# A change to a kernel

A Trainium2 kernel in raw Bass. Each change is traced through the code before it is run; then its result is given, and at the end why.

## The inputs

From the reference program:

~~~python
kernel_name = 'mk_perceiver_d2_seqx_r4_be23e5'
~~~

The reference program's inputs, by name, type and shape:

~~~text
x: float32 [32, 32, 256]
ctx_1024: float32 [32, 257, 256]
L0_xattn_w_q: float32 [256, 256]
L0_xattn_w_k: float32 [256, 256]
L0_xattn_w_v: float32 [256, 256]
L0_xattn_w_o: float32 [256, 256]
L0_xattn_b_o: float32 [256]
L0_attn_norm_w: float32 [256]
L0_attn_W_in: float32 [1024, 256]
L0_attn_conv_w: float32 [512, 1, 4]
L0_attn_conv_b: float32 [512]
L0_attn_W_x: float32 [192, 512]
L0_attn_W_dt: float32 [512, 64]
L0_attn_b_dt: float32 [512]
L0_attn_A_log: float32 [512, 64]
L0_attn_Dp: float32 [512]
L0_attn_W_out: float32 [256, 512]
L0_ffn_g1: float32 [256]
L0_ffn_g2: float32 [256]
L0_ffn_Wq: float32 [256, 256]
L0_ffn_Wkc: float32 [64, 256]
L0_ffn_Wvc: float32 [64, 256]
L0_ffn_Wo: float32 [256, 256]
L0_ffn_Wr: float32 [8, 256]
L0_ffn_expert_bias: float32 [8]
L0_ffn_sW1: float32 [256, 256]
L0_ffn_sW2: float32 [256, 256]
L0_ffn_sW3: float32 [256, 256]
L0_ffn_eW1: float32 [8, 256, 256]
L0_ffn_eW2: float32 [8, 256, 256]
L0_ffn_eW3: float32 [8, 256, 256]
L1_attn_Wq: float32 [256, 256]
L1_attn_Wk: float32 [256, 256]
L1_attn_Wv: float32 [256, 256]
L1_attn_conv_q: float32 [256, 4]
L1_attn_conv_k: float32 [256, 4]
L1_attn_conv_v: float32 [256, 4]
L1_attn_W_init: float32 [1, 16, 16, 16]
L1_attn_ln_gamma: float32 [16]
L1_attn_ln_beta: float32 [16]
L1_attn_Wg: float32 [256, 256]
L1_attn_Wo: float32 [256, 256]
L1_ffn_gate_w: float32 [256, 8]
L1_ffn_gate_b: float32 [8]
L1_ffn_w1: float32 [8, 256, 512]
L1_ffn_b1: float32 [8, 512]
L1_ffn_w2: float32 [8, 512, 256]
L1_ffn_b2: float32 [8, 256]
~~~

## The kernel

This version passes the check below. Parts that the changes do not touch are left out, as marked.

~~~python
from contextlib import ExitStack
import concourse.bass as bass
import numpy as np
from concourse import mybir
ALU = mybir.AluOpType
ACT = mybir.ActivationFunctionType
AX = mybir.AxisListType
F32 = mybir.dt.float32
BF16 = mybir.dt.bfloat16
U32 = mybir.dt.uint32
P = 128
B = 32
L = 32
T = B * L
D = 256
DC = D // P
HALF = 512
NH = T // HALF
TT = T // P
SK = 257
XH = 16
DK = D // XH
# ... lines 23 to 29 left out
BIG = 1e30
# ... lines 31 to 50 left out
class Sems:
    def __init__(self, nc, ctx, first):
        self.nc, self.ctx, self.made, self.base = nc, ctx, {}, {}
        self.count = {}
        for stage, n, means in NORMS:
            if stage >= first:
                for kind, events in (("in", 1), ("mean", means), ("xc", means), ("sq", NH), ("var", NH), ("sd", NH), ("rec", NH), ("bc", NH),
                                     ("out", NH if means else NH * DC)):
                    self.add(f"{n}_{kind}", f"norm_{kind}", events)
        for stage, n, groups, a, d in DENSE:
            if stage >= first:
                for kind, events in (("mm", groups), ("ev_a", a), ("ev_d", d)):
                    self.add(f"{n}_{kind}", f"dense_{kind}", events)
        for stage, shared, n, events in SHARED:
            if stage >= first:
                self.add(n, shared, events)
    def add(self, name, shared, events):
# ... lines 68 to 75 left out
    def at(self, name, n):
        return self[name], self.base.get(name, (name, 0))[1] + n
class Chain:
    def __init__(self, eng, sem):
        self.eng, self.sem, self.n = eng, sem, 0
    def link(self, ins):
        self.n += 1
        ins.then_inc(self.sem, 1)
        self.eng.wait_ge(self.sem, self.n)
    def step(self, ins):
        self.n += 1
        ins.then_inc(self.sem, 1)
    def sync(self):
        self.eng.wait_ge(self.sem, self.n)
def build(nc, A, out, first=0, last=5):
    ctx = ExitStack()
    with ctx:
        S = Sems(nc, ctx, first)
        ar = ctx.enter_context(nc.sbuf_tensor("arena", [P, 51 * 1024], F32))
        ps = ctx.enter_context(nc.psum_tensor("ps", [P, 8, HALF], F32))
        dist = nc.dram_tensor("dist", (3, T, 87), F32, kind="Internal").ap()
        def view(off, *shape):
            n = int(np.prod(shape))
            v = ar[:, off:off + n]
            if len(shape) == 1:
                return v
            names = "abcd"[:len(shape)]
            return v.rearrange(f"p ({' '.join(names)}) -> p {' '.join(names)}", **dict(zip(names, shape)))
        def bview(off, *shape):
            n = int(np.prod(shape))
            v = ar[:, off:off + (n + 1) // 2].bitcast(BF16)
            if len(shape) == 1:
                return v
            names = "abcd"[:len(shape)]
            return v.rearrange(f"p ({' '.join(names)}) -> p {' '.join(names)}", **dict(zip(names, shape)))
# ... lines 111 to 113 left out
        EXTRA = 46 * K + 64
# ... lines 115 to 119 left out
        identb = bview(CONST + 428, P)
# ... lines 121 to 125 left out
        def load(sp, name, *pairs, shared=None):
            if shared:
                S.add(name, shared, 16 * len(pairs))
# ... lines 129 to 133 left out
        def dense_pe(pe, name, groups, owners, banks):
            nb = len(banks)
            for g, (rows, pairs) in enumerate(groups):
# ... lines 137 to 139 left out
                for k, (lhsT, rhs) in enumerate(pairs):
# ... lines 141 to 166 left out
        def norm_act(act, name, src, sq, eps_n, rms=False):
# ... lines 168 to 174 left out
            for h in range(NH):
                act.wait_ge(*S.at(f"{name}_var", h + 1))
                nc.scalar.activation(n_sd[:, 4 * h:4 * h + 4], ps[:, h, 4 * h:4 * h + 4], ACT.Sqrt,
                                     bias=eps[:, eps_n:eps_n + 1]).then_inc(S[f"{name}_sd"], 1)
        def norm_dve(ch, name, src, xc, dst, rms=False, gain=None):
            dve = ch.eng
            if not rms:
                for h in range(NH):
                    dve.wait_ge(*S.at(f"{name}_mean", h + 1))
                    sl = slice(h * HALF, (h + 1) * HALF)
                    nc.vector.tensor_tensor(xc[:, :, sl], src[:, :, sl],
                                            ps[:, h:h + 1, :].broadcast_to([P, DC, HALF]),
                                            ALU.subtract).then_inc(S[f"{name}_xc"], 1)
# ... lines 188 to 191 left out
            for h in range(NH):
                dve.wait_ge(*S.at(f"{name}_bc", h + 1))
                sl = slice(h * HALF, (h + 1) * HALF)
# ... lines 195 to 204 left out
        x0 = dict(
            wq=view(20 * K, DC, D), wk=view(20 * K + 512, DC, D), wv=view(21 * K, DC, D), wo=view(21 * K + 512, DC, D),
            bo=view(22 * K, DC),
            slope=bview(22 * K + 16, 4, P), pos=bview(22 * K + 16 + 256, SK + 1),
# ... lines 209 to 214 left out
            plast=view(12 * K, 4, B), pick=view(12 * K + 128, 2, P), own=view(12 * K + 384, L),
# ... lines 216 to 227 left out
        def x_loads(sp):
            load(sp, "ld_x", (x0["wq"], A["L0_xattn_w_q"]), (x0["wk"], A["L0_xattn_w_k"]),
                 (x0["wv"], A["L0_xattn_w_v"]), (x0["wo"], A["L0_xattn_w_o"]), (x0["bo"], A["L0_xattn_b_o"]), (x0["cl"], A["ctx_lastT"]),
                 *((x0["slope32"][r:r + 6], A["c_slope"]) for r in (0, 64)), *((x0["pos32"][r:r + 6], A["c_pos"]) for r in (0, 64)),
                 (x0["pick"], A["c_pick"]), (x0["own"], A["c_own"]), shared="loads")
# ... lines 233 to 240 left out
        def x_pe(pe):
# ... lines 242 to 269 left out
            def scores(b, j):
# ... lines 271 to 274 left out
                for c in range(DC):
                    for k in range(2):
                        g, r = 2 * c + k, slice(64 * k, 64 * k + 64)
                        nc.tensor.matmul(ps[:, g, 0:SK], x0["qb"][j][r, g * P:(g + 1) * P], x0["kT"][j][r, c, :],
                                         start=True, stop=False)
                    for k in range(2):
                        g, r = 2 * c + k, slice(64 * k, 64 * k + 6)
# ... lines 282 to 329 left out
        def x_act(act):
            act.wait_ge(*S.at("ld_const", dma_n["ld_const"]))
            norm_act(act, "xn", Xn, Xo, 0)
            def keys(b, j):
                act.wait_ge(*S.at("x_k", b + 1))
                nc.scalar.copy(x0["kT"][j], ps[:, 4:6, 0:SK]).then_inc(S["x_kev"], 1)
            def exps(b, j):
                act.wait_ge(*S.at("x_max", b + 1))
                for g in range(4):
                    nc.scalar.activation(x0["p"][j][:, g, :], ps[:, g, 0:SK], ACT.Exp,
                                         bias=x0["st"][j][:, 0, g:g + 1],
                                         accum_out=x0["st"][j][:, 1, g:g + 1]).then_inc(S["x_exp"], 1)
            def turned(b):
                act.wait_ge(*S.at("x_pt", 2 * b + 1))
                act.wait_ge(*S.at("x_or", b + 1))
                nc.scalar.copy(x0["pT"][:, 0, :], ps[:, 4, :]).then_inc(S["x_pt0ev"], 1)
            keys(0, 0)
            exps(0, 0)
            with act.Fori(0, B // 2 - 1) as i:
                b = 2 * i
                keys(b + 1, 1)
                turned(b)
                exps(b + 1, 1)
                keys(b + 2, 0)
                turned(b + 1)
                exps(b + 2, 0)
            keys(B - 1, 1)
            turned(B - 2)
            exps(B - 1, 1)
            turned(B - 1)
        def x_dve(ch):
# ... lines 361 to 370 left out
            ch.link(nc.vector.tensor_reduce(x0["par"], hmask.rearrange("p (a i) -> p i a", i=2), AX.X, ALU.add))
            nc.vector.tensor_copy(x0["vl"].rearrange("p c b -> p (c b)"), ps[:, 0, 0:DC * B]).then_inc(S["x_vlast"], 1)
            for r in (slice(0, 6), slice(64, 70)):
# ... lines 374 to 387 left out
            def outs(b):
# ... lines 389 to 395 left out
                nc.vector.scalar_tensor_tensor(out=Xo[:, :, bass.ds(b * L, L)], in0=two[:, :, 0, :], scalar=x0["par"][:, 0:1],
                                               in1=om, op0=ALU.mult, op1=ALU.add).then_inc(S["x_or"], 1)
# ... lines 398 to 416 left out
            for g in range(4):
                nc.vector.tensor_tensor(x0["spread"][:, g], x0["plast"][:, g, :].unsqueeze(2).broadcast_to([P, B, L]),
                                        x0["own"].unsqueeze(1).broadcast_to([P, B, L]), ALU.mult).then_inc(S["x_spread"], 1)
            outs(B - 1)
            dve.wait_ge(*S.at("x_vlast", 1))
            for g in range(4):
                c, h = g // 2, g % 2
                dve.wait_ge(*S.at("x_last", g + 1))
                ch.link(nc.vector.tensor_tensor(
# ... lines 426 to 428 left out
                nc.vector.tensor_tensor(half(Xo, c, h), half(Xo, c, h), half(x0["last"], c, h),
                                        ALU.add).then_inc(S["x_whole"], 1)
            for g in range(4):
                m, h = g // 2, g % 2
                dve.wait_ge(*S.at("xw_mm", g + 1))
                ch.link(nc.vector.scalar_tensor_tensor(out=half(xT, m, h), in0=ps[:, g, :], scalar=x0["bo"][:, m:m + 1],
                                                       in1=half(xT, m, h), op0=ALU.add, op1=ALU.add))
# ... lines 436 to 479 left out
        m_diag = view(EXTRA, IC, KW, P)
# ... lines 481 to 484 left out
        TAIL = EXTRA + 2048
# ... lines 486 to 506 left out
        def m_load(sp):
# ... lines 508 to 513 left out
            with nc.allow_non_contiguous_dma(reason="the bias as one row"):
# ... lines 515 to 580 left out
        def m_pe(pe):
# ... lines 582 to 587 left out
            def product(bank, rows, pairs, done):
                for k, (lhsT, rhs) in enumerate(pairs):
# ... lines 590 to 647 left out
            def spread(n, weights, g, t, u):
# ... lines 649 to 651 left out
                for jj in range(2):
                    r = slice(32 * (2 * u + jj), 32 * (2 * u + jj) + 32)
# ... lines 654 to 704 left out
        def m_act(act):
            act.wait_ge(*S.at("ld_m0", dma_n["ld_m0"]))
            for c in range(IC):
                for j in range(KW):
                    nc.scalar.activation(m_diag[:, c, j, :], ident, ACT.Copy,
                                         scale=m_cw[:, c, j:j + 1]).then_inc(S["m_taps"], 1)
# ... lines 711 to 716 left out
            for h in range(NH):
                for c in range(IC):
                    g = IC * h + c
                    act.wait_ge(*S.at("mc_mm", g + 1))
                    nc.scalar.activation(half(m_u, c, h), ps[:, g, :], ACT.Silu,
                                         bias=m_cb1[:, c:c + 1]).then_inc(S["mc_ev_a"], 1)
                act.wait_ge(*S.at("m_dtmm", h + 1))
                nc.scalar.copy(m_dt[0:64, h * HALF:(h + 1) * HALF], ps[0:64, IC * h, :]).then_inc(S["m_dtev"], 1)
                act.wait_ge(*S.at("m_cmm", h + 1))
                per = PAIRS // NH
                for s in range(SEQS):
                    r = slice(NS * s, NS * s + NS)
                    nc.scalar.copy(m_C[r, h * per * L * SEQS:(h + 1) * per * L * SEQS]
# ... lines 730 to 732 left out
                nc.scalar.copy(m_Btok[:, 4 * h:4 * h + 4].rearrange("p q n -> p (q n)"),
# ... lines 734 to 740 left out
                nc.scalar.activation(m_e[:, 4 * h:4 * h + 4], m_e[:, 4 * h:4 * h + 4], ACT.Exp, scale=-1.0).then_inc(S["m_e"], 1)
# ... lines 742 to 746 left out
            nc.scalar.copy(m_EA, ps[:, 3, :]).then_inc(S["m_eaev"], 1)
            def decay(g, t, u):
                act.wait_ge(*S.at("m_use", fill_x(g, t, u) + 1))
                nc.scalar.activation(m_xa[:, u, t % 2], m_xa[:, u, t % 2], ACT.Exp, scale=-1.0).then_inc(S["m_dec"], 1)
            def keep(n):
                v = n // YB
                act.wait_ge(*S.at("m_y", n + 1))
                if v >= 2 and n % YB == 0:
                    act.wait_ge(*S.at(f"m_yk{v % 2}", 32 * (v // 2)))
                nc.scalar.copy(m_ys[:, v % 2, n % YB, :], ps[:, 6 + n % 2, :]).then_inc(S["m_yev"], 1)
            for g in range(GROUPS):
                for t in range(L):
# ... lines 759 to 761 left out
                    if L * g + t >= 2:
                        keep(L * g + t - 2)
            for n in range(L * GROUPS - 2, L * GROUPS):
                keep(n)
        LOG1P = (1.0, -0.49999982118, 0.33332559466, -0.24987269938, 0.19890744985, -0.16105680168,
                 0.12418411672, -0.08244141191, 0.04147793353, -0.01340739243, 0.00203021383)
        def m_dve(ch):
# ... lines 769 to 778 left out
            ch.link(nc.vector.tensor_reduce(two, ident.rearrange("p (j r) -> p r j", r=32)[:, 0:SEQS, :], AX.X, ALU.add))
            nc.vector.tensor_copy(m_sel, two.unsqueeze(2).broadcast_to([P, SEQS, NS])).then_inc(S["m_selok"], 1)
            for h in range(NH):
                e, p = (v[:, 4 * h:4 * h + 4] for v in (m_e, m_p))
                dve.wait_ge(*S.at("m_e", h + 1))
                ch.link(nc.vector.tensor_scalar(p, e, LOG1P[-1], None, ALU.mult))
                for k in range(len(LOG1P) - 2, 0, -1):
                    ch.link(nc.vector.scalar_tensor_tensor(out=p, in0=p, scalar=LOG1P[k], in1=e,
                                                           op0=ALU.add, op1=ALU.mult))
                nc.vector.scalar_tensor_tensor(out=p, in0=p, scalar=LOG1P[0], in1=e,
                                               op0=ALU.add, op1=ALU.mult).then_inc(S["m_log"], 1)
# ... lines 790 to 801 left out
            def state(g, t, u):
# ... lines 803 to 810 left out
                nc.vector.tensor_tensor(m_h[:, u, t % 2], m_xa[:, u, t % 2], ps[:, ring(n):ring(n) + 2, :],
                                        ALU.add).then_inc(S["m_use"], 1)
# ... lines 813 to 819 left out
            for h in range(NH):
                for c in range(IC):
                    dve.wait_ge(*S.at("m_yT", IC * h + c + 1))
                    nc.vector.scalar_tensor_tensor(out=half(m_yg, c, h), in0=half(m_u, c, h),
                                                   scalar=m_dp[:, c:c + 1], in1=ps[:, 4 * h + c, :],
                                                   op0=ALU.mult, op1=ALU.add).then_inc(S["my_ev"], 1)
            dve.wait_ge(*S.at("m_res", 1))
            for g in range(4):
                m, h = g % 2, g // 2
                dve.wait_ge(*S.at("mo_mm", g + 1))
                ch.link(nc.vector.tensor_tensor(half(xT, m, h), half(xT, m, h), ps[:, g, :], ALU.add))
        def m_pool(pool):
# ... lines 832 to 834 left out
            nc.gpsimd.tensor_tensor(xT, xT, U[1], ALU.add).then_inc(S["m_res"], 1)
# ... lines 836 to 839 left out
            for h in range(NH):
                pool.wait_ge(*S.at("m_log", h + 1))
                pool.wait_ge(*S.at("md_ev", 8 * h + 8))
                for q in range(4 * h, 4 * h + 4):
                    nc.gpsimd.tensor_tensor(m_delta[:, q, :], m_delta[:, q, :], m_p[:, q, :],
                                            ALU.add).then_inc(S["m_delta"], 1)
# ... lines 846 to 861 left out
        def router_areas(o):
            return dict(w=view(o, DC, E), b=view(o + 16, E), lg=view(o + 24, TT, E), pr=view(o + 88, TT, E),
                        m8=view(o + 152, TT, E), ix=view(o + 216, TT, E).bitcast(U32), ixf=view(o + 280, TT, E),
                        e1=view(o + 344, TT, E), e2=view(o + 408, TT, E), s=view(o + 472, 4, TT),
                        cT=view(o + 512, T), cS=view(o + 512 + T, T), part=bview(o + 512 + 2 * T, 3, T))
# ... lines 867 to 882 left out
        def route_dve(ch, n, R, renorm):
            dve, ln = ch.eng, ch.link
# ... lines 885 to 888 left out
            ln(v.tensor_tensor(R["lg"], ps[:, 4, 0:TT * E].rearrange("p (t e) -> p t e", e=E),
                               R["b"].unsqueeze(1).broadcast_to([P, TT, E]), ALU.add))
            ln(v.tensor_reduce(R["s"][:, 0, :], R["lg"], AX.X, ALU.max))
            v.tensor_tensor(R["lg"], R["lg"], over_e(R["s"][:, 0, :]), ALU.subtract).then_inc(S[n + "_sub"], 1)
            dve.wait_ge(*S.at(n + "_exp", 1))
            ln(v.tensor_reduce(R["s"][:, 0, :], R["pr"], AX.X, ALU.add))
            ln(v.reciprocal(R["s"][:, 0, :], R["s"][:, 0, :]))
            ln(v.tensor_tensor(R["pr"], R["pr"], over_e(R["s"][:, 0, :]), ALU.mult))
            for t in range(TT):
                ch.step(v.max(R["m8"][:, t, :], R["pr"][:, t, :]))
            ch.sync()
            for t in range(TT):
                ch.step(v.max_index(R["ix"][:, t, :], R["m8"][:, t, :], R["pr"][:, t, :]))
# ... lines 902 to 904 left out
            if renorm:
                v.tensor_tensor(R["s"][:, 1, :], w2, w1, ALU.subtract).then_inc(S[n + "_d"], 1)
                dve.wait_ge(*S.at(n + "_e2", 1))
                ln(v.tensor_scalar(R["s"][:, 1, :], R["s"][:, 2, :], 1.0, None, ALU.add))
# ... lines 909 to 911 left out
            for k, (w, e) in enumerate(((w1, "e1"), (w2, "e2"))):
                ln(v.tensor_tensor(R[e], iota8.unsqueeze(1).broadcast_to([P, TT, E]), over_e(R["ixf"][:, :, k]),
                                   ALU.is_equal))
                ln(v.tensor_tensor(R[e], R[e], over_e(w), ALU.mult))
            v.tensor_tensor(R["e1"], R["e1"], R["e2"], ALU.add).then_inc(S[n + "_cm"], 1)
            dve.wait_ge(*S.at(n + "_cT", 1))
            ln(v.tensor_copy(R["cT"][0:E, :], ps[0:E, 5:7, :].rearrange("p a b -> p (a b)")))
        def route_parts(ch, n, R):
            rest, part = R["cT"], R["part"]
            ch.eng.wait_ge(*S.at(n + "_zero", 1))
            for k in range(3):
# ... lines 923 to 926 left out
                ch.link(ins)
                ch.link(nc.vector.tensor_tensor(R["cS"][0:E, :], rest[0:E, :], part[0:E, k, :], ALU.subtract))
# ... lines 929 to 953 left out
        def f_load(sp):
# ... lines 955 to 966 left out
            for g in range(TT):
                sp.dma_start(d_ctx[g], A["ctxT"][:, :, g * (SL * SK):(g + 1) * (SL * SK)]).then_inc(S[f"d_ctx{g % 2}"], 16)
# ... lines 969 to 974 left out
        def f_pe(pe):
# ... lines 976 to 990 left out
            def sc(t):
# ... lines 992 to 995 left out
                for hd in range(4):
                    r = slice(64 * (hd % 2), 64 * (hd % 2) + 64)
# ... lines 998 to 1027 left out
            def up(v, h, j, e):
# ... lines 1029 to 1050 left out
            up(0, 0, 1, None)
            up(1, 1, 1, None)
            down(0, 0, 1, True, False)
            def expert_pair(i, first_pair):
                for j in range(2):
                    v = 4 * i + 2 + 2 * j
                    pe.wait_ge(*S.at(f"fe_wt{j}", 32 * i + 32 + 32 * j))
                    up(v, 0, j, 2 * i + j)
                    down(v - 1, 1, 1 - j, first_pair and j == 0, False)
                    up(v + 1, 1, j, 2 * i + j)
# ... lines 1061 to 1065 left out
        def f_act(act):
# ... lines 1067 to 1069 left out
            for n in range(2):
                act.wait_ge(*S.at("f_v", n + 1))
                nc.scalar.copy(f_v[:, 4 * n:4 * n + 4, :].rearrange("p a b -> p (a b)"), ps[:, 6 + n, :])\
                    .then_inc(S["f_vev"], 1)
            for t in range(TT + 1):
                if t < TT:
                    act.wait_ge(*S.at("f_max", t + 1))
                    for hd in range(4):
                        nc.scalar.activation(f_S[t % 2][:, hd, :], f_S[t % 2][:, hd, :], ACT.Exp,
                                             bias=f_st[t % 2][:, 0, hd:hd + 1],
                                             accum_out=f_st[t % 2][:, 1, hd:hd + 1]).then_inc(S["f_exp"], 1)
                if t >= 1:
# ... lines 1082 to 1084 left out
                    nc.scalar.copy(f_pT[(t - 1) % 2], ps[:, 4 + (t - 1) % 2, :]).then_inc(S["f_ptev"], 1)
# ... lines 1086 to 1098 left out
        def f_dve(ch):
# ... lines 1100 to 1109 left out
            def soft(t):
# ... lines 1111 to 1114 left out
                nc.vector.tensor_tensor(f_S[t % 2].rearrange("p (o c) k -> p o c k", o=2),
                                        ps[:, 2 * (t % 2):2 * (t % 2) + 2, 0:2 * P].rearrange("p o (c k) -> p o c k", c=2),
                                        f_neg.unsqueeze(1).unsqueeze(1).broadcast_to([P, 2, 2, P]), ALU.add).then_inc(S["f_sm"], 1)
                dve.wait_ge(*S.at("f_sm", t + 1))
                ch.link(nc.vector.tensor_reduce(st[:, 2, :], f_S[t % 2], AX.X, ALU.max))
# ... lines 1120 to 1129 left out
            for g in range(4):
                m, h = g // 2, g % 2
                dve.wait_ge(*S.at("fw_mm", g + 1))
                ch.link(nc.vector.tensor_tensor(half(U[1], m, h), half(U[1], m, h),
                                                ps[:, (0, 1, 6, 7)[g], :], ALU.add))
# ... lines 1135 to 1138 left out
            def product(v, r, h, f, e):
# ... lines 1140 to 1145 left out
                if e:
                    dve.wait_ge(*S.at("fe_c", v - 1))
                    ins = nc.vector.tensor_tensor(f_h[h][:, f, :], f_sb, ps[:, 6 + h, :], ALU.mult)
# ... lines 1149 to 1161 left out
            for g in range(4):
                ch.link(nc.vector.tensor_tensor(half(xT, g // 2, g % 2), half(xT, g // 2, g % 2),
                                                ps[:, g, :], ALU.add))
        def heads_out(dve, t):
            dve.wait_ge(*S.at("f_pv", t + 1))
            for o in range(2):
                r = slice(64 * o, 64 * o + 64)
# ... lines 1169 to 1171 left out
        def f_pool(pool):
# ... lines 1173 to 1179 left out
            nc.gpsimd.tensor_tensor(xT, xT, U[1], ALU.add).then_inc(S["f_res"], 1)
        SEG = 3
        W = -(-SK // SEG)
        WW = W + 1
        SLOTS = L + SEG - 1
        PB = SEG * B
        SL = 4
        d_m2 = U[3]
        d_ctx = [view(28 * K + 2056 * g if g < TT - 1 else EXTRA, DC, SL * SK) for g in range(TT)]
        d_sq = [view(8 * K + 2056 * g, DC, SL * SK) for g in range(TT)]
        d_dt = [view(8 * K + 2056 * TT + 264 * g, SEG, WW) for g in range(TT)]
        d_bb = view(43280, TT)
        d_tm = [view(43296 + 256 * j, D) for j in range(2)]
        d_R = view(2 * K, SLOTS + 1, WW)
# ... lines 1194 to 1219 stand in the diff
                    sp.dma_start(d_ct[g][r], A["ctx_rows"][r, g * SL:g * SL + SL]).then_inc(S[f"d_rows{g // 4}"], 16)
        def d_pe(pe):
            norm_pe(pe, "dn", xT, U[2])
            def tile(g):
                if g < ACT_SQ:
                    pe.wait_ge(*S.at("d_sq", g + 1))
                else:
                    pe.wait_ge(*S.at("d_ss", g - ACT_SQ + 1))
                if g >= 4:
                    pe.wait_ge(*S.at("d_clip", 2 * g - 6))
                for k in range(DC):
                    for bi in range(SL):
                        own = slice(bi * SK, (bi + 1) * SK)
                        nc.tensor.matmul(ps[32 * bi:32 * bi + 32, g % 4, 0:SK],
                                         d_m2[:, k, g * P + 32 * bi:g * P + 32 * bi + 32],
                                         d_ctx[g][:, k, own], start=(k == 0), stop=False)
                for k in range(DC):
                    for bi in range(SL):
                        own = slice(bi * SK, (bi + 1) * SK)
                        mm = nc.tensor.matmul(ps[32 * bi:32 * bi + 32, g % 4, 0:SK], ones, d_sq[g][:, k, own],
# ... lines 1240 to 1242 left out
                pe.wait_ge(*S.at(f"d_ctx{j}", 16 * TT // 2))
            pe.wait_ge(*S.at("d_m2", 1))
            tile(0)
            pe.wait_ge(*S.at("d_tsq", 1))
            for g in range(TT):
                for k in range(DC):
                    mm = nc.tensor.matmul(ps[:, 4, g:g + 1], U[2][:, k, g * P:(g + 1) * P], ones[:, 0:1],
                                          start=(k == 0), stop=(k == 1))
            mm.then_inc(S["d_bb"], 1)
            for g in range(1, TT):
                tile(g)
            for n in range(SLOTS):
                s = SLOTS - 1 - n
                t = n // 9
                pe.wait_ge(*S.at("d_v", n + 1))
                nc.tensor.transpose(ps[0:W, t, :].bitcast(BF16)[:, (s - TURNED[t]) * PB:(s - TURNED[t] + 1) * PB],
                                    d_V[0:PB, s, 1:WW], identb[0:PB, 0:PB]).then_inc(S["d_vT"], 1)
            def turn(g):
                pe.wait_ge(*S.at("d_tm", g + 1))
                if g >= 2:
                    pe.wait_ge(*S.at("d_add", g - 1))
                for c in range(DC):
                    mm = nc.tensor.transpose(ps[:, 6 + g % 2, c * P:(c + 1) * P], d_tm[g % 2][:, c * P:(c + 1) * P], ident)
                mm.then_inc(S["d_tr"], 1)
            def expand(g):
                pe.wait_ge(*S.at(f"d_rows{g // 4}", 32 * 4))
                if g >= 2:
                    pe.wait_ge(*S.at("d_tm", g - 1))
                for k in range(SEG):
                    for bi in range(SL):
                        mm = nc.tensor.matmul(ps[32 * bi:32 * bi + 32, 4 + g % 2, 0:D],
# ... lines 1274 to 1280 stand in the diff
                turn(g - 1)
            turn(TT - 1)
        def d_act(act):
            def squares(g):
                nc.scalar.activation(d_sq[g], d_ctx[g], ACT.Square).then_inc(S["d_sq"], 1)
            def centred(h):
                act.wait_ge(*S.at("dn_xc", h + 1))
                nc.scalar.activation(U[2][:, :, h * HALF:(h + 1) * HALF], U[1][:, :, h * HALF:(h + 1) * HALF],
                                     ACT.Square).then_inc(S["dn_sq"], 1)
            def deviation(h):
                act.wait_ge(*S.at("dn_var", h + 1))
                nc.scalar.activation(n_sd[:, 4 * h:4 * h + 4], ps[:, h, 4 * h:4 * h + 4], ACT.Sqrt,
                                     bias=eps[:, 0:1]).then_inc(S["dn_sd"], 1)
            def root(g):
                act.wait_ge(*S.at("d_clip", 2 * g + 2))
                nc.scalar.activation(d_dt[g][:, 0, 2:WW], d_dt[g][:, 0, 2:WW], ACT.Sqrt).then_inc(S["d_sqrt"], 1)
                nc.scalar.activation(d_dt[g][:, 1:SEG, 1:WW], d_dt[g][:, 1:SEG, 1:WW], ACT.Sqrt).then_inc(S["d_sqrt"], 1)
# ... lines 1298 to 1302 left out
                centred(h)
            squares(1)
            for h in range(NH):
                deviation(h)
            squares(2)
            act.wait_ge(*S.at("dn_out", 2))
            nc.scalar.activation(U[2], U[1], ACT.Square).then_inc(S["d_tsq"], 1)
            squares(3)
            root(0)
# ... lines 1312 to 1326 stand in the diff
                    act.wait_ge(*S.at("d_tr", g - 1))
                nc.scalar.copy(d_tm[g % 2], ps[:, 4 + g % 2, 0:D]).then_inc(S["d_tm"], 1)
        def by_lane(n, k):
            return d_F[lane(k), n, 2:].rearrange("p (s m) -> p s m", m=WW)
        def by_slot(n):
            return d_F[0:PB, n, 2:].rearrange("p (s m) -> p s m", m=WW)
        def d_dve(ch):
            dve = ch.eng
            norm_dve(ch, "dn", xT, U[1], U[1])
            nc.vector.tensor_scalar(d_m2, U[1], -2.0, None, ALU.mult).then_inc(S["d_m2"], 1)
            for g in range(TT):
                ch.step(nc.vector.memset(d_dt[g][:, :, 0:1], 0.0))
            ch.sync()
            for g in range(TT):
                ch.step(nc.vector.memset(d_dt[g][:, 0, 1:2], BIG))
            dve.wait_ge(*S.at("d_bb", 1))
            ch.link(nc.vector.tensor_copy(d_bb, ps[:, 4, 0:TT]))
            for g in range(TT):
                dve.wait_ge(*S.at("d_ab", g + 1))
                own = d_bb[:, g:g + 1]
                nc.vector.tensor_scalar(d_dt[g][:, 0, 2:WW], ps[:, g % 4, 0:W - 1], own, 0.0, ALU.add,
                                        ALU.max).then_inc(S["d_clip"], 1)
                nc.vector.tensor_scalar(d_dt[g][:, 1:SEG, 1:WW],
                                        ps[:, g % 4, W - 1:SK].rearrange("p (k i) -> p k i", i=W), own, 0.0, ALU.add,
                                        ALU.max).then_inc(S["d_clip"], 1)
            R, least, D_ = d_R[0:PB], d_least[0:PB], d_D[0:PB]
            E_, VD, V_ = d_E[0:PB], d_VD[0:PB], d_V[0:PB]
            lf, dg, up = (by_slot(n) for n in range(3))
            ch.step(nc.vector.memset(R[:, 0, :], BIG))
            ch.step(nc.vector.memset(d_least[lane(0), :, 0:1], BIG))
            for k in range(SEG):
                if k:
                    ch.step(nc.vector.memset(d_D[lane(k), 0:k], BIG))
                if k < SEG - 1:
                    ch.step(nc.vector.memset(d_D[lane(k), k + L:SLOTS], BIG))
            ch.step(nc.vector.memset(d_F[0:PB, :, 0:2], 0.0))
            for v in (lf, dg, up):
                ch.step(nc.vector.memset(v[:, :, 0:1], 0.0))
            ch.step(nc.vector.memset(E_, 0.0))
# ... lines 1366 to 1419 stand in the diff
                nc.vector.tensor_tensor(dst, dst, ps[:, 6 + g % 2, 0:D].rearrange("p (c j) -> p c j", c=DC),
                                        ALU.add).then_inc(S["d_add"], 1)
            dve.wait_ge(*S.at("d_add", TT))
        def d_pool(pool):
            pool.wait_ge(*S.at("dn_in", 1))
            for j in range(2):
# ... lines 1426 to 1447 stand in the diff
        t_sq = [U[9], U[10]]
        t_v = view(22 * K, TT, D)
        t_o = view(24 * K, TT, D)
        t_osq = view(18 * K, TT, D)
        t_qm = [view(26 * K + 2048 * j, DC, HPC, P) for j in range(2)]
        t_S = [view(30 * K + 2048 * j, XH, P) for j in range(2)]
        t_w = [view(34 * K + 512 * n, DC, D) for n in range(5)]
        t_W0 = view(37 * K, DC, P)
        t_tril = view(37 * K + 256, P)
# ... lines 1457 to 1462 left out
        def t_load(sp):
            sp.wait_ge(*S.at("tn_in", 1))
            load(sp, "ld_t", *((t_w[n], A["L1_attn_W" + x]) for n, x in enumerate("qkvgo")), (t_cw, A["L1_attn_conv"]),
# ... lines 1466 to 1543 left out
        def t_act(act):
            norm_act(act, "tn", U[1], U[2], 0)
            for g in range(16):
# ... lines 1547 to 1549 left out
                nc.scalar.copy(half(dst, m, h), ps[:, g % 8, :]).then_inc(S["tp_ev_a"], 1)
# ... lines 1551 to 1560 left out
            nc.scalar.activation(t_ns[:, 0, :], ps[:, 4, 0:2 * P], ACT.Sqrt, bias=eps[:, 3:4]).then_inc(S["t_root"], 1)
            silu(4)
            silu(5)
            for n in range(4):
                act.wait_ge(*S.at("t_vT", n + 1))
                nc.scalar.copy(t_v[:, 2 * n:2 * n + 2, :].rearrange("p a b -> p (a b)"), ps[:, 4 + (n + 1) % 4, :])\
                    .then_inc(S["t_vev"], 1)
            def evict(t):
                act.wait_ge(*S.at("t_om", t + 1))
                nc.scalar.copy(t_o[:, t, :], ps[:, 4 + t % 2, 0:D]).then_inc(S["t_oev"], 1)
            def squares(h):
                act.wait_ge(*S.at("t_cen", h + 1))
                own = slice(TT // NH * h, TT // NH * (h + 1))
                nc.scalar.activation(t_osq[:, own, :], t_o[:, own, :], ACT.Square).then_inc(S["t_osq"], 1)
            def deviation(h):
                act.wait_ge(*S.at("t_var", h + 1))
                nc.scalar.activation(t_st[:, 1, h * TG:(h + 1) * TG], t_st[:, 0, h * TG:(h + 1) * TG], ACT.Sqrt,
                                     bias=eps[:, 0:1], scale=1.0 / DK).then_inc(S["t_sd"], 1)
# ... lines 1579 to 1586 left out
        def t_dve(ch):
            dve, ln = ch.eng, ch.link
# ... lines 1589 to 1591 left out
            for n in range(6):
# ... lines 1593 to 1596 left out
                ln(v.scalar_tensor_tensor(out=y, in0=x, scalar=t_cw[:, w, c, KW - 1:KW], in1=x,
                                          op0=ALU.mult, op1=ALU.add))
                for s in range(1, KW):
                    ins = v.scalar_tensor_tensor(out=y3[:, :, s:], in0=x3[:, :, :L - s],
                                                 scalar=t_cw[:, w, c, KW - 1 - s:KW - s], in1=y3[:, :, s:],
                                                 op0=ALU.mult, op1=ALU.add)
# ... lines 1603 to 1627 left out
            def centre(h):
                dve.wait_ge(*S.at("t_oev", TT // NH * (h + 1)))
                o4 = heads(t_o, h)
                ln(v.tensor_reduce(stat(0, h), o4, AX.X, ALU.add))
                ln(v.tensor_scalar(stat(1, h), stat(0, h), 1.0 / DK, None, ALU.mult))
                v.tensor_tensor(o4, o4, wide(stat(1, h)), ALU.subtract).then_inc(S["t_cen"], 1)
            def variance(h):
                dve.wait_ge(*S.at("t_osq", h + 1))
                v.tensor_reduce(stat(0, h), heads(t_osq, h), AX.X, ALU.add).then_inc(S["t_var"], 1)
            def scaled(h):
# ... lines 1638 to 1642 left out
                v.tensor_tensor(o4, o4, t_bet.unsqueeze(1).broadcast_to([P, TG, DK]), ALU.add).then_inc(S["t_ln"], 1)
# ... lines 1644 to 1659 left out
            for g in range(4):
                m, h = g % 2, g // 2
                dve.wait_ge(*S.at("to_mm", g + 1))
                ln(v.tensor_tensor(half(xT, m, h), half(xT, m, h), ps[:, 4 + g, :], ALU.add))
# ... lines 1664 to 1693 left out
        def g_pe(pe):
# ... lines 1695 to 1698 left out
            def up(v, h, j, e):
# ... lines 1700 to 1724 left out
            def expert_pair(i, first_pair):
                for j in range(2):
                    v = 4 * i + 2 * j
                    pe.wait_ge(*S.at(f"ge_wt{j}", 48 * i + 48))
                    up(v, 0, j, 2 * i + j)
                    if not (first_pair and j == 0):
                        down(v - 1, 1, 1 - j, False)
                    up(v + 1, 1, j, 2 * i + j)
# ... lines 1733 to 1737 left out
        def g_act(act):
            norm_act(act, "gn", U[1], U[2], 0)
            route_act(act, "gr", f_R, False)
            def relu(r, f, j):
# ... lines 1742 to 1744 left out
                nc.scalar.activation(g_sa[:, f % 2, :], ps[:, 4 + f % 2, :], ACT.Relu,
                                     bias=g_b1[j][:, f:f + 1]).then_inc(S["ge_sa"], 1)
# ... lines 1747 to 1754 left out
        def g_dve(ch):
# ... lines 1756 to 1774 left out
            for g in range(4):
                ch.link(nc.vector.tensor_tensor(half(xT, g // 2, g % 2), half(xT, g // 2, g % 2),
                                                ps[:, g, :], ALU.add))
# ... lines 1778 to 1787 left out
        def _(sp):
            x_load(sp)
            for s in range(first, last + 1):
# ... lines 1791 to 1795 left out
        def _(dve):
            ch = Chain(dve, S["dve_own"])
            dve.wait_ge(*S.at("ld_const", dma_n["ld_const"]))
            ch.link(nc.vector.tensor_copy(identb, ident))
            for s in range(first, last + 1):
# ... lines 1801 to 1804 left out
        def _(act):
            for s in range(first, last + 1):
                stages[s][2](act)
        @block.gpsimd
        def _(pool):
            for s in range(first, last + 1):
                stages[s][4](pool)
        @block.tensor
        def _(pe):
            for s in range(first, last + 1):
# ... lines 1815 to 1821 left out
def constants():
    def split(v):
        parts = []
        for _ in range(3):
# ... lines 1826 to 1849 left out
    c["c_neg"] = np.where(tok[:, None] == tok[None], 0.0, -BIG).astype(np.float32)
    c["c_tril"] = ((tok[:, None] == tok[None]) & (p[:, None] <= p[None])).astype(np.float32)
    return c
def layout(inputs):
# ... lines 1854 to 1885 left out
    back = np.concatenate([ctx[:, ::-1], np.zeros((B, 3 * rt - SK, D), np.float32)], axis=1)
    a["ctx_rows"] = np.ascontiguousarray(back.reshape(B, 3, rt, D).transpose(2, 0, 1, 3))
    pre = "L1_attn_"
    for x in "qkvgo":
        a[pre + "W" + x] = feat(inputs[pre + "W" + x])
# ... lines 1891 to 1919 left out
~~~

## The check

Each version is built for the chip and then run in the instruction-level simulator with its race detector on. The run must end, and the outputs must be finite and agree with the reference within bounds. A version can fail by a data race, a semaphore race, a deadlock, NaN or inf, wrong values, a read of memory that it has not written, or a refusal by the build. The simulator fills memory that was never written with NaN and refuses most reads of bytes that still belong to an earlier tile. The race detector takes semaphore waits and drains, with what follows from them, as order. Queue order serves between TensorE's matmuls and transposes, except in the row-tile case below; on another engine it does not order a compute instruction's write after an earlier compute instruction's read, whatever the distance. It also counts as data races, when nothing orders them, two engines on one PSUM bank and 32-partition quadrant, reads included; two matmuls from different row tiles of one tiling mode into one bank and quadrant; and two Pool instructions in which different Q7 cores both read or both write the same 16 partitions, the cores being counted from each operand's start partition. A wait on an engine's compute instruction covers its earlier compute instructions. Most reads of SBUF or PSUM bytes last written under another tensor's name are refused, padding included.

## Change 1, to the kernel above

~~~diff
--- before.py
+++ after.py
@@ -1194,26 +1194,31 @@
         d_E, d_VD = view(5093, WW), view(5093 + WW, 2, WW)
         d_F = bview(5376, 3, 2 + SLOTS * WW)
         d_V = bview(9816, SLOTS, WW)
-        d_stay = bview(11296, SLOTS, WW)
         d_least = view(12776, SLOTS, WW)
-        d_D = view(12776 + SLOTS * WW, SLOTS, WW)
+        d_D = view(EXTRA + 2056, SLOTS, WW)
         d_M = view(12776, SLOTS, PB)
         d_ct = [view(18696 + 3072 * g, SL, SEG, D) for g in range(TT)]
         ACT_SQ = 5
-        CHUNKS = ((0, 7), (7, 14), (14, 21), (21, 27), (27, SLOTS))
-        NC = len(CHUNKS) - 1
+        PER = 3
         TINY = 1e-30
         TURNED = (25, 16, 7, 0)
         def lane(k):
             return slice(B * k, B * k + B)
         def d_load(sp):
-            for g in range(TT):
+            def keep(g):
                 sp.wait_ge(*S.at("d_sqrt", 2 * g + 2))
-                sp.dma_start(dist[:, g * P:(g + 1) * P].rearrange("k p i -> p k i"), d_dt[g]).then_inc(S["d_out0"], 16)
-            sp.wait_ge(*S.at("d_out0", 16 * TT))
-            for k in range(SEG):
-                sp.dma_start(d_D[lane(k), k:k + L].rearrange("p j i -> p (j i)"),
-                             dist[k].rearrange("(b j) i -> b (j i)", j=L)).then_inc(S["d_back"], 16)
+                sp.dma_start(dist[:, g * P:(g + 1) * P].rearrange("k p i -> p k i"), d_dt[g]).then_inc(S[f"d_out{g % 2}"], 16)
+            def back(g):
+                sp.wait_ge(*S.at(f"d_out{g % 2}", 16 * (g // 2) + 16))
+                for k in range(SEG):
+                    r = slice(B * k + SL * g, B * k + SL * g + SL)
+                    sp.dma_start(d_D[r, k:k + L].rearrange("p j i -> p (j i)"),
+                                 dist[k, g * P:(g + 1) * P].rearrange("(b j) i -> b (j i)", j=L)).then_inc(S["d_back"], 16)
+            keep(0)
+            for g in range(1, TT):
+                keep(g)
+                back(g - 1)
+            back(TT - 1)
             sp.wait_ge(*S.at("d_ab", TT))
             for g in range(TT):
                 for r in (slice(0, 80), slice(80, W)):
@@ -1274,7 +1279,7 @@
                                               d_M[0:W, k:k + L, B * k + SL * g + bi], d_ct[g][0:W, bi, SEG - 1 - k, :],
                                               start=(k == 0), stop=(k == SEG - 1))
                 mm.then_inc(S["d_exp"], 1)
-            pe.wait_ge(*S.at("d_mev", len(TURNED)))
+            pe.wait_ge(*S.at("d_mev", SLOTS // PER))
             expand(0)
             for g in range(1, TT):
                 expand(g)
@@ -1312,15 +1317,22 @@
             squares(4)
             for g in range(1, TT):
                 root(g)
-            for n, (a, b) in enumerate(CHUNKS[:NC]):
-                act.wait_ge(*S.at("d_least", n + 1))
-                nc.scalar.activation(d_stay[0:PB, a:b, 1:WW], by_slot(2)[:, a:b, 1:WW], ACT.Copy,
-                                     bias=1.0, scale=-1.0).then_inc(S["d_sort"], 1)
-            for t, lo in enumerate(TURNED):
-                hi = TURNED[t - 1] if t else SLOTS
-                act.wait_ge(*S.at("d_vT", SLOTS - lo))
-                nc.scalar.copy(d_M[0:W, lo:hi].rearrange("p s b -> p (s b)"),
-                               ps[0:W, t, :].bitcast(BF16)[:, 0:(hi - lo) * PB]).then_inc(S["d_mev"], 1)
+            for s in range(SLOTS):
+                act.wait_ge(*S.at("d_fwd", max(3 * s, 1)))
+                nc.scalar.copy(d_least[lane(1), s, 0:1], d_R[lane(0), s, W:WW]).then_inc(S["d_least"], 1)
+            def turned(first, n):
+                lo, t = SLOTS - first - n, first // 9
+                act.wait_ge(*S.at("d_vT", first + n))
+                nc.scalar.copy(d_M[0:W, lo:lo + n].rearrange("p s b -> p (s b)"),
+                               ps[0:W, t, :].bitcast(BF16)[:, (lo - TURNED[t]) * PB:(lo + n - TURNED[t]) * PB])\
+                    .then_inc(S["d_mev"], 1)
+            for n in range(SLOTS - 1):
+                act.wait_ge(*S.at("d_v", n + 1))
+                for k in range(SEG - 1):
+                    nc.scalar.copy(d_E[lane(k), 0:1], d_V[lane(k + 1), SLOTS - 1 - n, W:WW]).then_inc(S["d_choice"], 1)
+                if n >= 4 and n % PER == 1:
+                    turned(n - 4, PER)
+            turned(SLOTS - 4, 4)
             for g in range(TT):
                 act.wait_ge(*S.at("d_exp", g + 1))
                 if g >= 2:
@@ -1366,54 +1378,43 @@
             ch.sync()
             ch.step(nc.vector.memset(d_E[lane(SEG - 1), 1:2], 1.0))
             ch.link(nc.vector.memset(d_R[lane(0), 0, 1:2], 0.0))
-            dve.wait_ge(*S.at("d_back", 16 * SEG))
-            def across(a, b):
-                ch.link(nc.vector.tensor_tensor(lf[:, a:b, W:0:-1], R[:, a:b, 0:W], R[:, a:b, 1:WW], ALU.is_gt))
-            def within(a, b):
-                return nc.vector.scalar_tensor_tensor(out=up[:, a:b, 1:WW], in0=lf[:, a:b, 1:WW], scalar=TINY,
-                                                      in1=least[:, a:b, W:0:-1], op0=ALU.mult, op1=ALU.is_gt)
-            def edges(a, b):
-                for k in range(SEG - 1):
-                    for v in (1, 2):
-                        ch.step(nc.vector.tensor_copy(by_lane(v, k)[:, a:b, 0:1], by_lane(v, k + 1)[:, a + 1:b + 1, W:WW]))
-                ch.sync()
-            for n, (a, b) in enumerate(CHUNKS):
-                for s in range(a, b):
-                    prev = R[:, s]
-                    nc.vector.tensor_tensor(least[:, s, 1:WW], prev[:, 1:WW], prev[:, 0:W], ALU.min).then_inc(S["d_fwd"], 1)
-                    for k in range(1, SEG):
-                        nc.vector.tensor_copy(d_least[lane(k), s, 0:1], d_R[lane(k - 1), s, W:WW]).then_inc(S["d_fwd"], 1)
-                    dve.wait_ge(*S.at("d_fwd", 4 * s + 3))
-                    nc.vector.tensor_tensor_scan(R[:, s + 1], least[:, s], D_[:, s], BIG,
-                                                 ALU.min, ALU.add).then_inc(S["d_fwd"], 1)
-                    dve.wait_ge(*S.at("d_fwd", 4 * s + 4))
-                across(a, b)
-                if n:
-                    dve.wait_ge(*S.at("d_xs", n))
-                    within(*CHUNKS[n - 1]).then_inc(S["d_least"], 1)
-            ch.link(nc.vector.tensor_tensor(least[:, a:b, 1:WW], R[:, a + 1:b + 1, 0:W], least[:, a:b, 1:WW], ALU.subtract))
-            ch.link(within(a, b))
-            ch.link(nc.vector.scalar_tensor_tensor(out=dg[:, a:b, 1:WW], in0=lf[:, a:b, 1:WW], scalar=0.0,
-                                                   in1=up[:, a:b, 1:WW], op0=ALU.is_equal, op1=ALU.is_gt))
-            ch.link(nc.vector.tensor_tensor(lf[:, a:b, 1:WW], lf[:, a:b, 1:WW], up[:, a:b, 1:WW], ALU.is_gt))
-            edges(a, b - 1)
+            dve.wait_ge(*S.at("d_back", 16 * SEG * TT))
+            for s in range(SLOTS):
+                prev = R[:, s]
+                nc.vector.tensor_tensor(least[:, s, 1:WW], prev[:, 1:WW], prev[:, 0:W], ALU.min).then_inc(S["d_fwd"], 1)
+                nc.vector.tensor_copy(d_least[lane(2), s, 0:1], d_R[lane(1), s, W:WW]).then_inc(S["d_fwd"], 1)
+                dve.wait_ge(*S.at("d_fwd", 3 * s + 2))
+                dve.wait_ge(*S.at("d_least", s + 1))
+                nc.vector.tensor_tensor_scan(R[:, s + 1], least[:, s], D_[:, s], BIG,
+                                             ALU.min, ALU.add).then_inc(S["d_fwd"], 1)
+                dve.wait_ge(*S.at("d_fwd", 3 * s + 3))
+            own = slice(1, WW)
+            ch.step(nc.vector.tensor_tensor(dg[:, :, W:0:-1], R[:, 0:SLOTS, 0:W], R[:, 0:SLOTS, own], ALU.is_le))
+            ch.link(nc.vector.tensor_tensor(least[:, :, own], R[:, 1:SLOTS + 1, 0:W], least[:, :, own], ALU.subtract))
+            ch.link(nc.vector.scalar_tensor_tensor(out=up[:, :, own], in0=dg[:, :, own], scalar=-TINY,
+                                                   in1=least[:, :, W:0:-1], op0=ALU.mult, op1=ALU.is_ge))
+            ch.step(nc.vector.scalar_tensor_tensor(out=lf[:, :, own], in0=dg[:, :, own], scalar=0.0,
+                                                   in1=up[:, :, own], op0=ALU.is_equal, op1=ALU.is_gt))
+            ch.sync()
+            ch.link(nc.vector.tensor_tensor(dg[:, :, own], dg[:, :, own], up[:, :, own], ALU.is_gt))
+            for k in range(SEG - 1):
+                for v in (1, 2):
+                    ch.step(nc.vector.tensor_copy(by_lane(v, k)[:, 0:SLOTS - 1, 0:1], by_lane(v, k + 1)[:, 1:SLOTS, W:WW]))
+            ch.sync()
             for n in range(SLOTS):
                 s = SLOTS - 1 - n
-                if s == a + 1:
-                    dve.wait_ge(*S.at("d_choice", NC))
-                    edges(0, a)
+                if n:
+                    dve.wait_ge(*S.at("d_choice", 2 * n))
                 nc.vector.tensor_tensor_scan(V_[:, s], d_F[0:PB, 2, 1 + s * WW:1 + s * WW + WW], E_, 0.0,
                                              ALU.mult, ALU.add).then_inc(S["d_v"], 1)
                 if n == SLOTS - 1:
                     break
                 dve.wait_ge(*S.at("d_v", n + 1))
-                for k in range(SEG - 1):
-                    nc.vector.tensor_copy(d_E[lane(k), 0:1], d_V[lane(k + 1), s, W:WW]).then_inc(S["d_bw"], 1)
                 nc.vector.tensor_tensor(VD, V_[:, s].unsqueeze(1).broadcast_to([PB, 2, WW]),
                                         d_F[0:PB, 0:2, 2 + s * WW:2 + s * WW + WW], ALU.mult).then_inc(S["d_bw"], 1)
-                dve.wait_ge(*S.at("d_bw", 4 * n + 3))
+                dve.wait_ge(*S.at("d_bw", 2 * n + 1))
                 nc.vector.tensor_tensor(E_[:, 1:WW], VD[:, 0, 1:WW], VD[:, 1, 0:W], ALU.add).then_inc(S["d_bw"], 1)
-                dve.wait_ge(*S.at("d_bw", 4 * n + 4))
+                dve.wait_ge(*S.at("d_bw", 2 * n + 2))
             for g in range(TT):
                 dve.wait_ge(*S.at("d_tr", g + 1))
                 dst = xT[:, :, g * P:(g + 1) * P]
@@ -1426,22 +1427,6 @@
                 pool.wait_ge(*S.at(f"d_ctx{j}", 16 * TT // 2))
             for g in range(ACT_SQ, TT):
                 nc.gpsimd.tensor_tensor(d_sq[g], d_ctx[g], d_ctx[g], ALU.mult).then_inc(S["d_ss"], 1)
-            R, least = d_R[0:PB], d_least[0:PB]
-            lf, dg, up = (by_slot(n) for n in range(3))
-            def leaving(n):
-                a, b = CHUNKS[n]
-                stay = d_stay[0:PB, a:b, 1:WW]
-                pool.wait_ge(*S.at("d_sort", n + 1))
-                nc.gpsimd.tensor_tensor(lf[:, a:b, 1:WW], lf[:, a:b, 1:WW], stay, ALU.mult).then_inc(S["d_ms"], 1)
-                pool.wait_ge(*S.at("d_ms", n + 1))
-                nc.gpsimd.tensor_tensor(dg[:, a:b, 1:WW], stay, lf[:, a:b, 1:WW], ALU.subtract).then_inc(S["d_choice"], 1)
-            for n, (a, b) in enumerate(CHUNKS[:NC]):
-                pool.wait_ge(*S.at("d_fwd", 4 * b))
-                nc.gpsimd.tensor_tensor(least[:, a:b, 1:WW], R[:, a + 1:b + 1, 0:W], least[:, a:b, 1:WW],
-                                        ALU.subtract).then_inc(S["d_xs"], 1)
-                if n:
-                    leaving(n - 1)
-            leaving(NC - 1)
         t_raw = [U[2], U[3], U[4]]
         t_g = U[5]
         t_x = [U[6], U[7], U[8]]
~~~

### Trace

1. The hunks, in order.
- Layout: `d_stay` and `CHUNKS` go. `d_D` moves from float 12776+34·87 to `EXTRA + 2056`. `PER = 3` is added.
- `d_load`: stores to `dist` alternate between `d_out0` and `d_out1`. The read-back into `d_D` is split per g (4 partitions per lane) and interleaved with the stores. `d_back` now totals 16·3·8.
- `d_pe`: the `d_mev` wait becomes `SLOTS // PER`.
- `d_act`: new copies into `d_least[lane(1), s, 0:1]` (increments `d_least`) and into `d_E[lane(k), 0:1]` (increments `d_choice`). The PSUM evacuation `turned` into `d_M` goes in pieces of 3 slots, interleaved with the backward pass; banks 0–3.
- `d_dve`: the forward loop has 3 `d_fwd` increments per slot, the choice masks are computed whole, and the backward loop has 2 `d_bw` increments per slot.
- `d_pool`: the chunk work and its waits on `d_fwd`, `d_sort` and `d_ms` go.

2. Constants. W = ceil(257/3) = 86, WW = 87, SLOTS = 34, PB = 96, TT = 8, SL = 4. `d_D` holds 34·87 = 2958 floats. K's definition is left out; with the arena at 51·1024 = 52224 floats and K = 1024, EXTRA = 47168. `d_D` spans 49224..52182, 42 floats inside the arena. `d_ctx[7]` occupies EXTRA..EXTRA+2·1028 = 49224, so the two abut without overlap.

3. Why the move matters. The old `d_D` (15734..18692) overlapped `d_sq[g]` (8192+2056g). The early `back(g)` now writes above 49224, clear of `d_sq`, `d_ctx` and `d_dt` (from 24640). `TAIL = EXTRA + 2048` of the earlier stage shares these bytes. `back(0)` follows `d_sqrt`, which descends from this stage's norm of `xT`; the tail's users are in lines left out.

4. `d_out` semaphores. Issue order: keep(0), keep(1), back(0), keep(2), back(1), keep(3), back(2). Can two stores on one semaphore be in flight and fill a count? back(0) waits `d_out0` ≥ 16 before keep(2) is issued. back(1) waits `d_out1` ≥ 16 before keep(3). back(2) waits `d_out0` ≥ 32 before keep(4). back(7) waits `d_out1` ≥ 16·3+16 = 64, from four stores. One store per semaphore is in flight at each wait. Whether `d_out1` and the event counts of `d_least`, `d_choice` and `d_mev` are declared anywhere could show only in lines left out.

5. Read-back shapes. back(g): partitions 32k+4g..32k+4g+4, 32·87 elements each; the source is 128 rows split as b = 4, j = 32. They match. The memsets write `d_D[lane(k), 0:k]` and `[k+L:SLOTS]`, disjoint from `k:k+L`. DVE waits for 384 = 24 DMAs × 16, the full total, before the first scan.

6. Forward loop. Per s the increments are min (3s+1), copy (3s+2), scan (3s+3). ACT waits `max(3s, 1)`. For s = 0 the count 1 is the first min, an instruction that covers the earlier DVE memsets of `R[:, 0, :]`. For s = 1 the count 3 is the scan writing `R[:, 1]`; for s = 33, 99 is the scan writing `R[:, 33]`. ACT writes lane 1, column 0; the min writes columns 1..86; the DVE copy writes lane 2, column 0. The scan waits for 3s+2 and `d_least` ≥ s+1. Lane 0, column 0 comes from the BIG memset. No cycle: ACT(s) needs only scan s−1.

7. Masks. Old: lf₀ = diag > left, up = lf₀·TINY > diff. New: dg₀ = diag ≤ left = not lf₀, up = −TINY·dg₀ ≥ diff. With dg₀ = 0 it fires for diff ≤ 0, the old one for diff < TINY. With dg₀ = 1 it fires for diff ≤ −TINY, the old one for diff < 0. These agree at the scale of the distances. Row 0 becomes (dg₀==0) > up and row 1 dg₀ > up, equal to the old `lf·stay` and `stay − lf`. `ch.link` after the subtract covers the `ch.step` before it, and `ch.sync()` separates the read of `dg` from its rewrite.

8. Backward loop. Scan n reads `E_` and increments `d_v` to n+1. ACT waits n+1, then writes `d_E[lane(k), 0:1]` twice, giving `d_choice` = 2n+2. Scan n+1 waits 2(n+1). The DVE add writes only `E_[:, 1:WW]`. The last ACT trip, n = 32, gives 66 = 2·33 for scan 33. Counts close.

9. `turned` calls. n = 4, 7, …, 31 give first = 0, 3, …, 27: ten calls, plus turned(30, 4): 11 = 34 // 3, matching the PE wait. turned(0,3): lo = 31, t = 0, columns 6·96..9·96, wait `d_vT` ≥ 3. turned(27,3): lo = 4, t = 3; turned(30,4): lo = 0, wait 34. Every piece lies inside one bank's group and reads written columns. `d_M` overlays `d_least`; its first write follows `d_v` ≥ 5, later on DVE than the last read of `least`.

10. Does ACT now read a bank that PE is still writing? PE transposes n = 0..8 all write `ps[0:W, 0, :]`, partitions 0..85, each waiting only on `pe.wait_ge(*S.at("d_v", n + 1))`. turned(0,3) runs in ACT trip n = 4 after `d_v` ≥ 5 and `d_vT` ≥ 3. So transposes 0..2 precede it. Transposes 3 and 4 need `d_v` ≥ 4 and ≥ 5, both met; ACT does not wait for their `d_vT`, and PE has no wait on `d_mev` here. Transpose 5 needs scan 5, which waits `d_choice` ≥ 10, incremented by the copies issued before turned, so it is free of turned as well. ACT's read (slots 33..31) and PE's writes (slots 30, 29, 28) touch different columns of bank 0 in quadrants 0–2. The Trainium skill, PSUM — Partial Sum Buffer, states that two engines on one bank and quadrant collide even at disjoint columns, and the check counts this as a data race. The old waits `SLOTS - lo` = 9, 18, 27, 34 each came after the last transpose of that bank. No line orders the new pair.

11. Repeats. turned(3,3) waits 6 against transposes 6..8 in bank 0: the same conflict. turned(6,3) waits 9 and is clean. Banks 1 and 2 repeat the pattern; turned(27,3) waits 30 against transposes 30..33 in bank 3.

12. Remainder. The ScalarE copies start at partitions 0, 32 and 64 with 32 partitions, SBUF to SBUF; `d_E` is float32 written from bf16 `d_V`. The Pool removal leaves `d_xs`, `d_ms` and `d_sort` with no waiters in the printed lines.

13. Weighing. Space, DMA counts, forward and backward counts and mask values close. The first fault met is the unordered ScalarE read of PSUM bank 0 in turned(0,3) against TensorE transposes 3..8 into the same bank and quadrants; the missing order holds on every schedule. A build refusal from undeclared semaphores would come earlier, but the printed lines do not show one. The forecast is a data race.

Verdict before the run: it fails with a data race (chance of passing: 8 in 100).

### Result

The version failed with a data race.

~~~text
PsumBankConflict: PSUM bank conflict (core 0): Activation READ(ps) and the earlier PE WRITE(ps) both use PSUM bank 0, partitions 0-31, and nothing orders them: the earlier instruction is PE instruction #3760 and engine Activation is only synchronized with PE instructions through #3759.
Prior Instruction I-9829 :  PE Matmult wait:S[d_v]>=4 out=[dt.bfloat16@ps_set+480:[[8192, 86], [1, 96]]] in=[dt.bfloat16@arena_set+90968:[[104448, 96], [1, 96]], dt.bfloat16@arena_set+22243:[[104448, 96], [1, 86]]] start_tensor_calc=True stop_tensor_calc=True is_transpose=True tile_size=(128, 128) tile_position=(0, 0)  update:S[d_vT]++1
Current Instruction I-4868 : ACT TensorCopy wait:S[d_vT]>=3 out=[dt.float32@arena_set+15752:[[52224, 86], [1, 288]]] in=[dt.bfloat16@ps_set+576:[[8192, 86], [1, 288]]]  update:S[d_mev]++1
~~~

## Trying a fix

Step 10's fault: I-9829, the transpose with n = 3 (`d_v` ≥ 4, columns from 480), meets I-4868, `turned(0, 3)` (`d_vT` ≥ 3, columns from 576), in bank 0. Waiting for 9 there would deadlock through `d_choice`, so each piece needs its own bank, rotating over 0 to 3.

~~~diff
--- before.py
+++ after.py
@@ -1261,5 +1261,5 @@
                 t = n // 9
                 pe.wait_ge(*S.at("d_v", n + 1))
-                nc.tensor.transpose(ps[0:W, t, :].bitcast(BF16)[:, (s - TURNED[t]) * PB:(s - TURNED[t] + 1) * PB],
+                nc.tensor.transpose(ps[0:W, min(n // PER, SLOTS // PER - 1) % 4, :].bitcast(BF16)[:, (s - TURNED[t]) * PB:(s - TURNED[t] + 1) * PB],
                                     d_V[0:PB, s, 1:WW], identb[0:PB, 0:PB]).then_inc(S["d_vT"], 1)
             def turn(g):
@@ -1325,5 +1325,5 @@
                 act.wait_ge(*S.at("d_vT", first + n))
                 nc.scalar.copy(d_M[0:W, lo:lo + n].rearrange("p s b -> p (s b)"),
-                               ps[0:W, t, :].bitcast(BF16)[:, (lo - TURNED[t]) * PB:(lo + n - TURNED[t]) * PB])\
+                               ps[0:W, first // PER % 4, :].bitcast(BF16)[:, (lo - TURNED[t]) * PB:(lo + n - TURNED[t]) * PB])\
                     .then_inc(S["d_mev"], 1)
             for n in range(SLOTS - 1):
~~~

While piece p is copied, PE can reach only piece p + 1, in the next bank. Piece p + 4 reuses the bank; its `d_v` waits descend from `d_choice` increments issued after that copy. The last four slots share bank 2 on both sides, columns stay below 864, and `d_mev` stays at 11. The remaining risk is a fault hidden behind this one, such as an unordered use of the new `d_D` bytes or a count in left-out lines. Chance of passing: 85 in 100.

The patched version passed the check.

The pass confirms that rotating the banks removes the conflict; the patched version was not run on a chip. The patch cures the fault and adds no wait, so the piecewise copies stay interleaved with the backward pass. "each piece needs its own bank" is too strong: the pieces could also be copied after the last transpose of their bank, with `t = n // 9` kept, at the cost of starting them later.

## Why change 1 failed

The rule is the check's: two engines may not use one PSUM bank and quadrant unordered, reads included. In the original kernel the same transposes were safe because each copy waited `SLOTS - lo` (9, 18, 27, 34), after its bank's last transpose.

On a chip. The Trainium skill, PSUM — Partial Sum Buffer, states that such overlap raises an error and corrupts reads even at disjoint columns, so on a chip the run would be reported as an error, with wrong data likely, when the accesses overlap (not run).

The trace in hindsight. Step 10 decided it, and it holds. Step 2 rested on a guessed K = 1024; the spacing of the views (`wk` of 512 floats at `20 * K + 512`, `wv` at `21 * K`) fits it. Steps 3 and 4 rested partly on left-out lines. The result settles the doubt in steps 4 and 13 about a refusal: the build accepted `d_out1`, and the patched version, whose edits do not touch the declarations, passed with the same event counts. It leaves the `d_D` placement, counts and masks unchanged, so those closures hold in the simulator. The repeats in step 11 are the same fault, and the bank rotation removes them too. Two ranges were too wide. Step 13 sets `turned(0, 3)` against transposes 3..8, but only 3..5 are unordered with it, as step 10 found: scan 6 waits for `d_choice` ≥ 12, whose copies ACT issues in trip 5, after that piece. Likewise step 11 sets `turned(27, 3)` against transposes 30..33, but scan 33 waits for `d_choice` ≥ 66 from trip 32, after that piece in trip 31, so only 30..32 are unordered.

To carry over. When a PSUM evacuation is split into smaller pieces and started earlier, check for each piece that every earlier TensorE write into that bank and quadrant is ordered before it, by its own wait or through a chain of waits, whatever the columns. Check also that any later write into that bank is ordered after the read, by a wait of its own or through a chain of other waits.
